# A change to a kernel

A Trainium2 kernel in raw Bass. Each change is traced through the code before it is run; then its result is given, and at the end why.

## The inputs

From the reference program:

~~~python
kernel_name = 'mk_perceiver_d2_seqx_r8_4eccc6'
~~~

The reference program's inputs, by name, type and shape:

~~~text
x: float32 [8, 32, 256]
ctx_2048: float32 [8, 512, 256]
mask_BxS2_bk0: bool [8, 512]
L0_attn_norm_w: float32 [256]
L0_attn_norm_b: float32 [256]
L0_attn_x_proj_w: float32 [256, 256]
L0_attn_dt_proj_w: float32 [256, 128]
L0_attn_dt_proj_b: float32 [256]
L0_attn_A_log: float32 [256, 64]
L0_attn_D_param: float32 [256]
L0_attn_out_proj_w: float32 [256, 256]
L0_ffn_gate_w: float32 [256, 64]
L0_ffn_bias: float32 [64]
L0_ffn_w_gate: float32 [64, 256, 96]
L0_ffn_w_up: float32 [64, 256, 96]
L0_ffn_w_down: float32 [64, 96, 256]
L0_ffn_ws_gate: float32 [256, 96]
L0_ffn_ws_up: float32 [256, 96]
L0_ffn_ws_down: float32 [96, 256]
L1_xattn_Wq: float32 [256, 256]
L1_xattn_bq: float32 [256]
L1_xattn_Wkv: float32 [256, 512]
L1_xattn_bkv: float32 [512]
L1_xattn_Wp: float32 [256, 256]
L1_xattn_bp: float32 [256]
L1_attn_W_in: float32 [1024, 256]
L1_attn_conv_w: float32 [512, 1, 4]
L1_attn_conv_b: float32 [512]
L1_attn_W_out: float32 [256, 512]
L1_attn_W_mlp1: float32 [1024, 256]
L1_attn_W_mlp2: float32 [256, 1024]
L1_ffn_gate_weight: float32 [16, 256]
L1_ffn_w_gate: float32 [16, 256, 176]
L1_ffn_w_up: float32 [16, 256, 176]
L1_ffn_w_down: float32 [16, 176, 256]
L1_ffn_ws_gate: float32 [256, 352]
L1_ffn_ws_up: float32 [256, 352]
L1_ffn_ws_down: float32 [352, 256]
~~~

## The kernel

This version passes the check below. Parts that the changes do not touch are left out, as marked.

~~~python
import concourse.bass as bass
from concourse import mybir
from contextlib import ExitStack
F32 = mybir.dt.float32
BF16 = mybir.dt.bfloat16
F16 = mybir.dt.float16
I32 = mybir.dt.int32
ALU = mybir.AluOpType
ACT = mybir.ActivationFunctionType
AX = mybir.AxisListType
ds = bass.ds
P = 128
B, L, D = 8, 32, 256
T = B * L
TC = T // P
KC = D // P
S = 512
# ... lines 18 to 22 left out
N = 64
# ... lines 24 to 37 left out
H, HD = 16, 16
# ... lines 39 to 41 left out
class Steps:
    def __init__(self, eng, sem):
        self.eng, self.sem, self.n = eng, sem, 0
    def __call__(self, ins):
        self.n += 1
        ins.then_inc(self.sem, 1)
        self.eng.wait_ge(self.sem, self.n)
class LayerNorm:
# ... lines 50 to 58 left out
    def vector(self, dve, step, out, in_, done=None, each=None):
# ... lines 60 to 66 left out
        nc.vector.tensor_scalar(self.ve[:, :], self.mv[:, :, 1], LN_EPS, None, ALU.add).then_inc(self.var_ready, 1)
# ... lines 68 to 81 left out
        else:
            last.then_inc(done, 1)
# ... lines 84 to 92 left out
def keep_warm(nc, g, bank, count, width=4):
    moving = g["onesb"][:, :].unsqueeze(1).to_broadcast([P, width, P])
    for _ in range(count):
        nc.tensor.matmul(bank[:, 0:width * P].rearrange("p (a b) -> p a b", a=width), g["identb"][:, :], moving,
                         start=True, stop=True)
# ... lines 98 to 103 left out
    def sem(name):
        return ctx.enter_context(nc.semaphore(name))
# ... lines 106 to 108 left out
    g["ident"] = sb("ident", [P, P])
# ... lines 110 to 112 left out
    g["before"] = sb("before_bf16", [P, P], BF16)
    g["zeros"] = sb("zeros", [P, P])
# ... lines 115 to 121 left out
def xattn0_stage(nc, d, g):
    ctx, sb, banks, sem = scope(nc)
    x, ident, identb = g["x"], g["ident"], g["identb"]
    with ctx:
# ... lines 126 to 139 left out
        ps = banks("a_psum")
        ln = LayerNorm(nc, sb, sem, "a_ln")
        chain = sem("a_dve_chain")
# ... lines 143 to 157 left out
        with nc.Block() as block:
# ... lines 159 to 172 left out
            def _(pool):
# ... lines 174 to 181 left out
                nc.gpsimd.affine_select(out=g["before"][:, :], in_=g["before"][:, :], compare_op=ALU.is_gt, fill=0.0,
                                        base=0, pattern=[[1, P]], channel_multiplier=-1).then_inc(consts, 1)
                pool.wait_ge(consts, 9)
            @block.vector
            def _(dve):
# ... lines 187 to 191 left out
                step(nc.vector.tensor_scalar(negm[:, :, :], mask[:, :, :], NEG, -NEG, ALU.mult, ALU.add))
                step(nc.vector.tensor_reduce(valid[:, :], mask[:, :, :], AX.X, ALU.max))
                for t in range(TC):
# ... lines 195 to 197 left out
                    step(nc.vector.tensor_tensor(sc[:, t, :], sc[:, t, :], negm[:, t, :], ALU.add))
                    nc.vector.tensor_reduce(nmax[:, t:t + 1], sc[:, t, :], AX.X, ALU.max,
                                            negate=True).then_inc(max_ready, 1)
                for t in range(TC):
                    dve.wait_ge(exp_ready, t + 1)
                    step(nc.vector.reciprocal(rden[:, t:t + 1], den[:, t:t + 1]))
                    step(nc.vector.tensor_tensor(rden[:, t:t + 1], rden[:, t:t + 1], valid[:, t:t + 1], ALU.mult))
                    dve.wait_ge(read_ready, t + 1)
                    step(nc.vector.scalar_tensor_tensor(x[:, t, :], ps[:, 6 + t, 0:D], rden[:, t:t + 1], x[:, t, :],
                                                        ALU.mult, ALU.add))
            @block.scalar
            def _(act):
                ln.scalar(act)
                act.wait_ge(xnT_psum, 1)
                nc.scalar.activation(xnT[:, :, :], ps[:, 7, :].rearrange("p (k t) -> p k t", k=KC),
                                     ACT.Copy).then_inc(xnT_ready, 1)
# ... lines 214 to 217 left out
                for t in range(TC):
                    act.wait_ge(expT_psum, t + 1)
                    nc.scalar.activation(exT[:, t, :, :], ps[:, 2 + t, :].rearrange("p (c q) -> p c q", q=P),
                                         ACT.Copy).then_inc(expT_ready, 1)
            @block.tensor
            def _(pe):
                pe.wait_ge(consts, 9)
                pe.wait_ge(xn_ready, 1)
                transpose_tokens(nc, ps[:, 7, :], xn, ident).then_inc(xnT_psum, 1)
# ... lines 227 to 235 left out
                for t in range(TC):
                    pe.wait_ge(exp_ready, t + 1)
                    for c in range(S // P):
                        last = nc.tensor.transpose(ps[:, 2 + t, c * P:(c + 1) * P], ex[:, t, c * P:(c + 1) * P],
                                                   ident[:, :])
# ... lines 241 to 247 left out
                            last = nc.tensor.matmul(ps[j * L:(j + 1) * L, 6 + t, 0:D], exT[:, t, c, j * L:(j + 1) * L],
                                                    ctxk[:, b * (S // P) + c, :], start=(c == 0), stop=(c == S // P - 1))
                    last.then_inc(read_ready, 1)
def scan_stage(nc, d, g):
    ctx, sb, banks, sem = scope(nc)
    x, ident = g["x"], g["ident"]
    DCH = D // P
# ... lines 255 to 261 stand in the diff
        outwT = sb("b_outwT", [P, KC, D])
        cols = sb("b_cols", [P, 4, DCH])
        A = sb("b_A", [P, DCH, N])
        z = sb("b_z", [P, TC, D])
        zn = sb("b_zn", [P, TC, D])
        znT = sb("b_znT", [P, KC, T])
        zDT = sb("b_zDT", [P, KC, T])
        drT = sb("b_drT", [P, T])
        dtT = sb("b_dtT", [P, DCH, T])
        dtxT = sb("b_dtxT", [P, DCH, T])
        dtx = sb("b_dtx", [P, TC, D])
        bc = sb("b_bc", [P, TC, 2 * N])
        cT = sb("b_cT", [N, T])
        bdiag = [sb(f"b_bdiag{t}", [P, N, P]) for t in range(TC)]
# ... lines 276 to 285 stand in the diff
        w_in = sem("b_w_in")
        zn_ready = sem("b_zn_ready")
        zT_psum = sem("b_zT_psum")
        znT_ready = sem("b_znT_ready")
        proj_psum = sem("b_proj_psum")
        drT_ready = sem("b_drT_ready")
        bc_ready = sem("b_bc_ready")
        dt_psum = sem("b_dt_psum")
        cT_psum = sem("b_cT_psum")
        cT_ready = sem("b_cT_ready")
        cT_stored = sem("b_cT_stored")
        cb_in = sem("b_cb_in")
        spe_ready = sem("b_spe_ready")
        spu_ready = sem("b_spu_ready")
        spl_ready = sem("b_spl_ready")
        dt_ready = sem("b_dt_ready")
# ... lines 302 to 308 stand in the diff
        dA_ready = sem("b_dA_ready")
# ... lines 310 to 316 stand in the diff
        yT_ready = sem("b_yT_ready")
        out_psum = sem("b_out_psum")
        spent_before = g["spent"]
# ... lines 320 to 340 stand in the diff
                for dst, name in ((xpT, "xprojT"), (dtwT, "dtwT"), (cols, "cols0"), (A, "A_log"), (outwT, "outwT")):
                    sp.dma_start(dst[:], d[name]).then_inc(w_in, 16)
                sp.wait_ge(cT_ready, 1)
                sp.dma_start(d["c_scratch"], cT[:, :]).then_inc(cT_stored, 16)
                sp.wait_ge(cT_stored, 16)
                src = d["c_scratch"].rearrange("(g n) t -> g (n t)", n=NT)
                for q in range(4):
                    part = slice(q * TILES // 4, (q + 1) * TILES // 4)
                    sp.dma_start(cb[:, part, :], src[part, :].partition_broadcast(P)).then_inc(cb_in, 16)
                    sp.wait_ge(cb_in, 16 * (q + 1))
            @block.gpsimd
            def _(pool):
                for spent in spent_before:
                    pool.sem_clear(spent)
                for s in range(2):
# ... lines 356 to 372 stand in the diff
                lnA.vector(dve, step, z, x)
                lnB.vector(dve, step, zn, z)
                nc.vector.tensor_copy(lnA.std[:, :], lnB.rstd[:, :]).then_inc(zn_ready, 1)
                dve.wait_ge(w_in, 80)
                dve.wait_ge(zT_psum, 1)
                for k in range(KC):
                    step(nc.vector.tensor_scalar(znT[:, k, :], ps[:, 0, k * T:(k + 1) * T], cols[:, 0, k:k + 1],
                                                 cols[:, 1, k:k + 1], ALU.mult, ALU.add))
                    step(nc.vector.tensor_scalar(zDT[:, k, :], ps[:, 1, k * T:(k + 1) * T], cols[:, 3, k:k + 1],
                                                 None, ALU.mult))
                nc.vector.tensor_copy(lnA.std[:, :], lnB.rstd[:, :]).then_inc(znT_ready, 1)
                dve.wait_ge(proj_psum, 1)
                nc.vector.tensor_copy(drT[:, :], ps[:, 2, 0:T]).then_inc(drT_ready, 1)
# ... lines 386 to 445 stand in the diff
                lnA.scalar(act)
                lnB.scalar(act)
                act.wait_ge(w_in, 80)
                astep(nc.scalar.activation(A[:, :, :], A[:, :, :], ACT.Exp))
                astep(nc.scalar.activation(A[:, :, :], A[:, :, :], ACT.Copy, scale=-1.0))
                act.wait_ge(dt_psum, 1)
                for k in range(DCH):
                    astep(nc.scalar.activation(sp_l[:, k, :], ps[:, 4, k * T:(k + 1) * T], ACT.Abs,
                                               bias=cols[:, 2, k:k + 1]))
# ... lines 455 to 477 stand in the diff
                pe.wait_ge(zn_ready, 1)
                transpose_tokens(nc, ps[:, 0, :], zn, ident)
                transpose_tokens(nc, ps[:, 1, :], z, ident).then_inc(zT_psum, 1)
                keep_warm(nc, g, ps[:, 7, :], 13)
                pe.wait_ge(znT_ready, 1)
                pe.wait_ge(w_in, 80)
                for k in range(KC):
                    nc.tensor.matmul(ps[:, 2, 0:T], xpT[:, k, 0:RANK], znT[:, k, :], start=(k == 0), stop=(k == KC - 1))
                for t in range(TC):
                    for k in range(KC):
                        last = nc.tensor.matmul(ps[:, 3, t * 2 * N:(t + 1) * 2 * N], znT[:, k, t * P:(t + 1) * P],
# ... lines 489 to 491 left out
                for k in range(DCH):
                    last = nc.tensor.matmul(ps[:, 4, k * T:(k + 1) * T], dtwT[:, k * P:(k + 1) * P], drT[:, :],
                                            start=True, stop=True)
                last.then_inc(dt_psum, 1)
                pe.wait_ge(bc_ready, 1)
                for t in range(TC):
# ... lines 498 to 556 stand in the diff
        self.shared, self.unroll = shared, unroll
    def parts(self, w, width):
        n = KC * width
        return (w[:, 0:n].rearrange("p (k f) -> p k f", k=KC), w[:, n:2 * n].rearrange("p (k f) -> p k f", k=KC),
                w[:, 2 * n:].rearrange("p (c m) -> p c m", m=D))
MOE1 = Moe("f", NG1, EPG1, W1, W1, 1)
def row_chunks(width):
    return [(c, min(P, width - c * P)) for c in range(-(-width // P))]
def route1_logits(nc, dve, step, r, sem_max):
    dve.wait_ge(r.logits_ready, 1)
    step(nc.vector.tensor_reduce(r.nmax[:, :], r.logits_psum, AX.X, ALU.max, negate=True))
    step(nc.vector.tensor_tensor(r.scores[:, :, :], r.logits_psum,
                                 r.nmax[:, :].unsqueeze(2).to_broadcast([P, TC, E1]), ALU.add))
    nc.vector.tensor_copy(r.logit[:, :, :], r.scores[:, :, :]).then_inc(sem_max, 1)
def route1(nc, dve, step, r, sem_exp, g):
    dve.wait_ge(sem_exp, 1)
    step(nc.vector.tensor_reduce(r.sum[:, :], r.scores[:, :, :], AX.X, ALU.add))
    step(nc.vector.reciprocal(r.sum[:, :], r.sum[:, :]))
    step(nc.vector.tensor_tensor(r.ext[:, :, 0:E1], r.scores[:, :, :],
                                 r.sum[:, :].unsqueeze(2).to_broadcast([P, TC, E1]), ALU.mult))
# ... lines 577 to 585 left out
PAIRS = GRP // 2
# ... lines 587 to 595 left out
def route0(nc, step, r, sem_sel, sem_w):
    step(nc.vector.tensor_tensor(r.ext[:, :, 0:E0], r.scores[:, :, :],
                                 r.bias[:, :].unsqueeze(1).to_broadcast([P, TC, E0]), ALU.add))
# ... lines 599 to 603 left out
    step(nc.vector.tensor_tensor(r.gext[:, :, 0:G0], r.m8[:, :, :, 0], r.m8[:, :, :, 1], ALU.add))
# ... lines 605 to 608 left out
    step(nc.vector.tensor_scalar(r.gneg[:, :, :], r.gmask[:, :, :], NEG, -NEG, ALU.mult, ALU.add))
    e4 = r.ext[:, :, 0:E0].rearrange("p t (q e) -> p t q e", q=G0)
    step(nc.vector.tensor_tensor(e4, e4, r.gmask[:, :, :].unsqueeze(3).to_broadcast([P, TC, G0, per]), ALU.mult))
    step(nc.vector.tensor_tensor(e4, e4, r.gneg[:, :, :].unsqueeze(3).to_broadcast([P, TC, G0, per]), ALU.add))
# ... lines 613 to 617 left out
    step(nc.vector.tensor_scalar(r.pos[:, :, :], r.sel[:, :, :], -FAR, FAR, ALU.mult, ALU.add))
# ... lines 619 to 624 left out
def moe0_stage(nc, d, g):
    ctx, sb, banks, sem = scope(nc)
    x, ident = g["x"], g["ident"]
    XT, GU, AT, ST, OUT, ACC = range(6)
    with ctx:
# ... lines 630 to 663 left out
        late = sb("w0_late", [P, 2, SLOT0])
        g["w0"] = g["w0"] + [late[:, s, :] for s in range(2)]
        ps = banks("c_psum")
# ... lines 667 to 671 left out
        out_psum = ps[:, OUT, :].rearrange("p (q c) -> p q c", q=PAIRS)
# ... lines 673 to 675 left out
        chain = sem("c_dve_chain")
# ... lines 677 to 710 left out
        with nc.Block() as block:
# ... lines 712 to 721 left out
            def _(pool):
                nc.gpsimd.memset(r.ext[:, :, E0:], NEG).then_inc(pads_ready, 1)
                nc.gpsimd.memset(r.gext[:, :, G0:], NEG).then_inc(pads_ready, 1)
                nc.gpsimd.iota(slot_i[:, :], [[1, CAP0]], base=0, channel_multiplier=0).then_inc(slots_ready, 1)
# ... lines 726 to 731 left out
                nc.gpsimd.tensor_tensor(xr[:, :, :], xn[:, :, :], xp[0][:, :, :], ALU.subtract).then_inc(rest_ready, 1)
                pool.wait_ge(part_ready, 2)
                pool.wait_ge(rest_ready, 1)
                nc.gpsimd.tensor_tensor(xp[2][:, :, :], xr[:, :, :], xp[1][:, :, :], ALU.subtract).then_inc(part_ready, 1)
# ... lines 736 to 746 left out
            def _(dve):
# ... lines 748 to 758 left out
                nc.vector.tensor_tensor(r.pos[:, :, :], r.pos[:, :, :], count_psum, ALU.add).then_inc(pos_ready, 1)
# ... lines 760 to 781 left out
                def keep_out(grp):
# ... lines 783 to 785 left out
                    nc.vector.tensor_copy(out[grp % 2][:, :, :], out_psum).then_inc(out_ready, 1)
# ... lines 787 to 800 left out
            def _(act):
                ln.scalar(act)
                act.wait_ge(xnT_done, 1)
                nc.scalar.activation(xnT[:, :, :], ps[:, OUT, :].rearrange("p (k t) -> p k t", k=KC),
                                     ACT.Copy).then_inc(xnT_ready, 1)
                act.wait_ge(xn_ready, 1)
                nc.scalar.activation(xp[0][:, :, :], xn[:, :, :], ACT.Copy).then_inc(part_ready, 1)
# ... lines 808 to 815 left out
                nc.scalar.activation(xp[1][:, :, :], xr[:, :, :], ACT.Copy).then_inc(part_ready, 1)
                act.wait_ge(shared_aT_done, 1)
                nc.scalar.activation(shared_aT[:, :, :], at_psum, ACT.Copy).then_inc(shared_aT_ready, 1)
                act.wait_ge(pads_ready, 6)
                def keep_gathered(grp):
# ... lines 821 to 823 left out
                    nc.scalar.activation(xT[grp % 2][:, :, 0:SLOTS], xt_psum, ACT.Copy).then_inc(xT_ready, 1)
# ... lines 825 to 829 left out
                def keep_aT(grp):
# ... lines 831 to 833 left out
                    nc.scalar.activation(aT[grp % 2][:, :, :], at_psum, ACT.Copy).then_inc(aT_ready, 1)
# ... lines 835 to 842 left out
            def _(pe):
                keep_warm(nc, g, ps[:, 7, :], 14)
                nc.tensor.matmul(ps[:, ACC, :].rearrange("p (a b) -> p a b", a=4), g["zeros"][:, :],
                                 g["zeros"][:, :].unsqueeze(1).to_broadcast([P, 4, P]), start=True, stop=False,
                                 skip_group_check=True)
                pe.wait_ge(xn_ready, 1)
                transpose_tokens(nc, ps[:, OUT, :], xn, ident).then_inc(xnT_done, 1)
# ... lines 850 to 860 left out
                for t in range(TC):
                    for u, part in ((0, gate_s), (1, up_s)):
                        at = t * GU0 + u * F0
# ... lines 864 to 878 left out
                    last = nc.tensor.matmul(count_psum[:, t, :], g["before"][:, :], r.selb[:, t, :], start=(t == 0), stop=True)
# ... lines 880 to 937 left out
                def add_back(grp):
                    pe.wait_ge(back_ready, grp + 1)
                    pe.wait_ge(out_ready, grp + 1)
                    for q in range(PAIRS):
                        for t in range(TC):
                            last = nc.tensor.matmul(acc[t], back[grp % 3][:, q, t * P:(t + 1) * P], out[grp % 2][:, q, :],
                                                    start=False, stop=(grp == NGRP - 1 and q == PAIRS - 1),
                                                    skip_group_check=True)
# ... lines 946 to 958 left out
def moe_stage(nc, d, g, moe):
    ctx, sb, banks, sem = scope(nc)
    x, ident = g["x"], g["ident"]
    nm = moe.name
    experts, top = E1, K1
    W, UN = moe.width, moe.unroll
    rc = row_chunks(W)
    rc_shared = row_chunks(moe.shared)
    with ctx:
# ... lines 968 to 986 left out
        ps = banks(nm + "_psum")
# ... lines 988 to 992 left out
        chain = sem(nm + "_dve_chain")
# ... lines 994 to 1020 left out
        with nc.Block() as block:
# ... lines 1022 to 1054 left out
            def _(act):
                ln.scalar(act)
                act.wait_ge(xnT_psum, 1)
                nc.scalar.activation(xnT[:, :, :], ps[:, 6, :].rearrange("p (k t) -> p k t", k=KC),
                                     ACT.Copy).then_inc(xnT_ready, 1)
# ... lines 1060 to 1089 left out
            def _(pe):
                keep_warm(nc, g, ps[:, 7, :], 17)
                pe.wait_ge(xn_ready, 1)
                transpose_tokens(nc, ps[:, 6, :], xn, ident).then_inc(xnT_psum, 1)
# ... lines 1094 to 1153 left out
def quantize_queries(nc, step, src, scaled, out, rest, s, rs, absmax, qs, done):
    f3, i3, q3, r3 = (a[:, :, :].rearrange("p t (h e) -> p (t h) e", e=HD) for a in (src, scaled, out, rest))
    axes = [P, TC * H, HD]
    step(nc.vector.tensor_reduce(absmax, f3, AX.X, ALU.max, apply_absolute_value=True))
# ... lines 1158 to 1173 left out
    nc.vector.tensor_copy(columns(2)[0], q3).then_inc(done, 1)
def kv_stage(nc, d, g):
    ctx, sb, banks, sem = scope(nc)
    x, ident, identb = g["x"], g["ident"], g["identb"]
    STEPS = NKC // KPS
    KEYS = KPS * P
    with ctx:
# ... lines 1181 to 1204 left out
        ps = banks("k_psum")
# ... lines 1206 to 1211 left out
        w_in = sem("k_w_in")
        bias_in = sem("k_bias_in")
        cT_in = [sem(f"k_ctxT_in{s}") for s in range(2)]
        chain = sem("k_dve_chain")
# ... lines 1216 to 1241 left out
        with nc.Block() as block:
            @block.sync
            def _(sp):
                sp.dma_start(bkv[:, :], d["bkv"]).then_inc(bias_in, 16)
                for dst, name in ((wq, "wq"), (bq, "bq"), (wkv, "wkv")):
                    sp.dma_start(dst[:], d[name]).then_inc(w_in, 16)
                for s in range(2):
                    sp.dma_start(cT[s][:, :, :], d["ctxT"][:, :, s * KEYS:(s + 1) * KEYS]).then_inc(cT_in[s], 16)
                def load(m, s, i, more):
                    if more:
# ... lines 1252 to 1255 left out
                        sp.dma_start(cT[s][:, :, :], d["ctxT"][:, :, ds(ahead, KEYS)]).then_inc(cT_in[s], 16)
                all_steps(sp, load)
            @block.vector
            def _(dve):
# ... lines 1260 to 1263 left out
                dve.wait_ge(w_in, 48)
# ... lines 1265 to 1275 left out
                def quantize_keys(m, s, i, more):
# ... lines 1277 to 1286 left out
                    nc.vector.tensor_tensor(i4, k4, rs4.unsqueeze(3).to_broadcast([P, KPS, H, HD]), ALU.mult).then_inc(k_read, 1)
# ... lines 1288 to 1290 left out
                    nc.vector.tensor_tensor(kq[s][:, :, :].rearrange("p c (h e) -> p (c h) e", e=HD), i3,
                                            sc[:, :].unsqueeze(2).to_broadcast([P, KPS * H, HD]), ALU.mult).then_inc(kq_ready, 1)
                    if isinstance(m, int) and m == STEPS - 1:
# ... lines 1294 to 1296 left out
                        nc.vector.tensor_tensor(rest[s][:, :, :], kq[s][:, :, :], parts[s][:, 0],
                                                ALU.subtract).then_inc(rest_ready, 1)
# ... lines 1299 to 1301 left out
                        nc.vector.tensor_tensor(parts[s][:, 2], rest[s][:, :, :], parts[s][:, 1],
                                                ALU.subtract).then_inc(part2_ready, 1)
# ... lines 1304 to 1313 left out
            def _(pool):
                nc.gpsimd.memset(bias_rows[:, :], 0.0).then_inc(bias_ready, 1)
                pool.wait_ge(bias_in, 16)
                for q in range(K_PARTS - 1):
                    pool.wait_ge(bias_ready, 2 + 2 * q)
                    nc.gpsimd.tensor_tensor(bias_rest[q][:, :], ([bkv] + bias_rest)[q][:, :], bias_part[q][:, :],
                                            ALU.subtract).then_inc(bias_ready, 1)
                pool.sem_inc(rest_ready, 2)
                def split(m, s, i, more):
# ... lines 1323 to 1325 left out
                    nc.gpsimd.tensor_tensor(rest[s][:, :, :], kq[s][:, :, :], parts[s][:, 0], ALU.subtract).then_inc(rest_ready, 1)
                    pool.wait_ge(part1_ready, m + 1)
                    nc.gpsimd.tensor_tensor(parts[s][:, 2], rest[s][:, :, :], parts[s][:, 1], ALU.subtract).then_inc(part2_ready, 1)
                all_steps(pool, split)
            @block.scalar
            def _(act):
# ... lines 1332 to 1334 left out
                nc.scalar.activation(bias_part[0][:, :], bkv[:, :], ACT.Copy).then_inc(bias_ready, 1)
                for q in range(1, K_PARTS):
                    act.wait_ge(bias_ready, 1 + 2 * q)
                    nc.scalar.activation(bias_part[q][:, :], bias_rest[q - 1][:, :], ACT.Copy).then_inc(bias_ready, 1)
                    if q == 1:
                        act.wait_ge(xnT_psum, 1)
                        nc.scalar.activation(xnT[:, :, :], ps[:, 4, :].rearrange("p (k t) -> p k t", k=KC),
                                             ACT.Copy).then_inc(xnT_ready, 1)
                act.wait_ge(bias_ready, 2 * K_PARTS)
                for q in range(K_PARTS):
                    row = slice(32 * q, 32 * q + 1)
                    nc.scalar.activation(bias_rows[row, :], bias_part[q][row, :], ACT.Copy).then_inc(bias_ready, 1)
# ... lines 1347 to 1349 left out
                def copy_values(m, s):
                    act.wait_ge(kv_psum, m + 1)
                    nc.scalar.activation(v[:, ds(m * KPS, KPS), :], psum_kv(s, 1), ACT.Copy).then_inc(v_read, 1)
                def copy_turned(m, s, i):
                    act.wait_ge(kT_psum, m + 3)
                    act.wait_ge(kT_stored[s], i * 16 + 16)
                    nc.scalar.activation(kT[s][:, :, :], psT[s], ACT.Copy).then_inc(kT_ready, 1)
                def store(m, s):
                    act.wait_ge(kT_ready, m + 3)
                    act.dma_start(g["kT_store"][:, :, ds(m * KEYS, KEYS)], kT[s][:, :, :]).then_inc(kT_stored[s], 16)
                def split(m, s, i, more):
                    act.wait_ge(kq_ready, m + 1)
                    act.wait_ge(kT_psum, m + 1)
                    nc.scalar.activation(parts[s][:, 0], kq[s][:, :, :], ACT.Copy).then_inc(part0_ready, 1)
# ... lines 1364 to 1370 left out
                    nc.scalar.activation(parts[s][:, 1], rest[s][:, :, :], ACT.Copy).then_inc(part1_ready, 1)
# ... lines 1372 to 1380 left out
            def _(pe):
# ... lines 1382 to 1384 left out
                transpose_tokens(nc, ps[:, 4, :], xn, ident).then_inc(xnT_psum, 1)
                pe.wait_ge(xnT_ready, 1)
                pe.wait_ge(w_in, 48)
# ... lines 1388 to 1392 left out
                def project(m, s, i):
                    pe.wait_ge(cT_in[s], i * 16 + 16)
                    pe.wait_ge(k_read, m + 1)
                    pe.wait_ge(v_read, m + 1)
                    for part in range(2):
                        cols = slice(part * D, (part + 1) * D)
                        for j in range(KPS):
                            for k in range(KC):
                                nc.tensor.matmul(psum_kv(s, part)[:, j, :], cT[s][:, k, j * P:(j + 1) * P], wkv[:, k, cols],
                                                 start=(k == 0), stop=False)
                            last = nc.tensor.matmul(psum_kv(s, part)[:, j, :], g["onesb"][0:K_PARTS * 32, :],
                                                    bias_rows[:, cols], start=False, stop=True)
                    last.then_inc(kv_psum, 1)
# ... lines 1406 to 1425 left out
def xattn1_stage(nc, d, g):
    ctx, sb, banks, sem = scope(nc)
    x, ident, identb = g["x"], g["ident"], g["identb"]
    QT = 4
    QUARTER = NK // QT
# ... lines 1431 to 1438 left out
    RING = tuple(j for j in BY_PE if j < 2) + ("values",) + tuple(j for j in BY_PE if j >= 2)
    TURN_BANK = 6
    with ctx:
# ... lines 1442 to 1467 left out
        ps = banks("d_psum")
        flat = ps[:, :, :].rearrange("p a b -> p (a b)")
        flatb = flat.bitcast(BF16)
        chain = sem("d_dve_chain")
        w_in = sem("d_w_in")
# ... lines 1473 to 1498 left out
        out_psum = sem("d_out_psum")
# ... lines 1500 to 1514 left out
        with nc.Block() as block:
            @block.sync
            def _(sp):
# ... lines 1518 to 1525 left out
                for dst, name in ((wp, "wp"), (bp, "bp")):
                    sp.dma_start(dst[:], d[name]).then_inc(w_in, 16)
# ... lines 1528 to 1542 left out
            def _(pool):
# ... lines 1544 to 1546 left out
                def scale_values(m, s):
                    cols = slice(m * HD, (m + 1) * HD)
                    if m >= 2:
                        pool.wait_ge(vh_ready, m - 1)
                    nc.gpsimd.tensor_tensor(vhf[s][:, :, :], g["v"][:, :, cols],
                                            rsv[:, cols].unsqueeze(1).to_broadcast([P, NKC, HD]), ALU.mult).then_inc(vhf_ready, 1)
                def round_head(m, s):
                    scale_values(m, s)
                    for j in range(APH):
# ... lines 1556 to 1562 left out
                        nc.gpsimd.tensor_scalar(tile_of(r, j), e[j], lift[t][:, f:f + 1], HALF_ULP_ONE, ALU.mult,
                                                ALU.add).then_inc(r_ready, 1)
# ... lines 1565 to 1567 left out
            def _(dve):
# ... lines 1569 to 1577 left out
                def value_scale():
                    dve.wait_ge(vall_ready, 1)
                    step(nc.vector.tensor_scalar(sv[:, :], vall[:, :], 1.0 / 127.0, 1e-8, ALU.mult, ALU.max))
                    nc.vector.reciprocal(rsv[:, :], sv[:, :]).then_inc(rsv_ready, 1)
                def search(m, j):
# ... lines 1583 to 1586 left out
                    if f == QT - 1:
                        dve.wait_ge(nm_ready, m * APH + (j + 1))
                        nc.vector.tensor_tensor_scan(mb[:, t, m, :], nm[:, t, m, :], log255[:, :], NEG, ALU.min,
                                                     ALU.add).then_inc(mb_ready, 1)
                def copy_even(m, j):
# ... lines 1592 to 1595 left out
                    nc.vector.tensor_scalar(pT[1 - m % 2][:, t, f * CPQ:(f + 1) * CPQ, :].rearrange("p c q -> p (c q)"),
                                            turn_tile(m, j), -HALF_ULP_ONE, None, ALU.add).then_inc(even_copied, 1)
# ... lines 1598 to 1621 left out
                nc.vector.tensor_tensor(dm[:, :, :, :], mb[:, :, :, QT - 1:QT].to_broadcast([P, TC, H, QT]), nm[:, :, :, :],
                                        ALU.subtract).then_inc(dm_ready, 1)
# ... lines 1624 to 1633 left out
                dve.wait_ge(w_in, 32)
                step(nc.vector.tensor_tensor(x[:, :, :], x[:, :, :], bp[:, :].unsqueeze(1).to_broadcast([P, TC, D]), ALU.add))
                dve.wait_ge(out_psum, 1)
                step(nc.vector.tensor_tensor(x[:, :, :], x[:, :, :], ps[:, 1, :].rearrange("p (t c) -> p t c", t=TC), ALU.add))
            @block.scalar
            def _(act):
                act.preload_act_table(ACT.Exp)
                for b in (0, 2):
                    act.wait_ge(qT_psum, b + 1)
                    nc.scalar.activation(qT[0:QROWS, b * HPB:(b + 1) * HPB, :],
                                         flatb[0:QROWS, b * HPB * T:(b + 1) * HPB * T]
                                         .rearrange("p (h t) -> p h t", h=HPB), ACT.Copy).then_inc(qTa_ready, 1)
# ... lines 1646 to 1656 left out
                def copy_odd(m, j):
# ... lines 1658 to 1661 left out
                    nc.scalar.activation(pT[1 - m % 2][:, t, f * CPQ:(f + 1) * CPQ, :].rearrange("p c q -> p (c q)"),
                                         turn_tile(m, j), ACT.Copy, bias=-HALF_ULP_ONE).then_inc(odd_copied, 1)
# ... lines 1664 to 1673 left out
                nc.scalar.activation(oT[:, :, :], ps[:, 0, :].rearrange("p (k t) -> p k t", k=KC),
                                     ACT.Copy).then_inc(oT_ready, 1)
            @block.tensor
            def _(pe):
# ... lines 1678 to 1687 left out
                def scores(m, j):
# ... lines 1689 to 1693 left out
                    for b in range(QUARTER // 512):
                        at = f * QUARTER + b * 512
# ... lines 1696 to 1698 left out
                def bank_free(m, use):
                    at = m * len(RING) + RING.index(use) - 2
# ... lines 1701 to 1747 left out
                transpose_tokens(nc, ps[:, 0, :], o, ident).then_inc(oT_psum, 1)
# ... lines 1749 to 1754 left out
                last.then_inc(out_psum, 1)
def rms_norm(nc, dve, step, out, in_, ss, root_ready, count, done):
# ... lines 1757 to 1760 left out
    nc.vector.tensor_tensor(out[:, :, :], in_[:, :, :], ss[:, :, 1:2].to_broadcast([P, TC, D]), ALU.mult).then_inc(done, 1)
def conv_stage(nc, d, g):
    ctx, sb, banks, sem = scope(nc)
    x, ident = g["x"], g["ident"]
    EC = INNER // P
    MC = MLP // P
    with ctx:
        w_in = g["w_inT"]
# ... lines 1769 to 1784 left out
        ps = banks("e_psum")
        ln = LayerNorm(nc, sb, sem, "e_ln")
        chain = sem("e_dve_chain")
# ... lines 1788 to 1799 left out
        out_psum = sem("e_out_psum")
# ... lines 1801 to 1916 left out
    ctx, sb, banks, sem = scope(nc)
# ... lines 1918 to 1925 left out
    ctx, sb, banks, sem = scope(nc)
# ... lines 1927 to 2013 left out
~~~

## The check

Each version is built for the chip and then run in the instruction-level simulator with its race detector on. The run must end, and the outputs must be finite and agree with the reference within bounds. A version can fail by a data race, a semaphore race, a deadlock, NaN or inf, wrong values, a read of memory that it has not written, or a refusal by the build. The simulator fills memory that was never written with NaN and refuses most reads of bytes that still belong to an earlier tile. The race detector takes semaphore waits and drains, with what follows from them, as order. Queue order serves between TensorE's matmuls and transposes, except in the row-tile case below; on another engine it does not order a compute instruction's write after an earlier compute instruction's read, whatever the distance. It also counts as data races, when nothing orders them, two engines on one PSUM bank and 32-partition quadrant, reads included; two matmuls from different row tiles of one tiling mode into one bank and quadrant; and two Pool instructions in which different Q7 cores both read or both write the same 16 partitions, the cores being counted from each operand's start partition. A wait on an engine's compute instruction covers its earlier compute instructions. Most reads of SBUF or PSUM bytes last written under another tensor's name are refused, padding included.

## Change 1, to the kernel above

~~~diff
--- before.py
+++ after.py
@@ -255,7 +255,9 @@
     NT = 4
     TILES = N // NT
     UN = 4
-    EDGES = (0, 2 * NT, N // 2, 13 * NT, N)
+    CHUNK = 2 * NT
+    POOLED = 10 * NT
+    SPARE = 3
     with ctx:
         xpT = sb("b_xprojT", [P, KC, D])
         dtwT = sb("b_dtwT", [P, D])
@@ -276,10 +278,11 @@
         cb = sb("b_cb", [P, TILES, TC * NT * P])
         dA = [sb(f"b_dA{s}", [P, TC * NT * P]) for s in range(2)]
         h = [sb(f"b_h{s}", [P, TC * NT * P]) for s in range(UN)]
-        sp_abs, sp_e, sp_u, sp_l, sp_z = (h[s][:, q * DCH * T:(q + 1) * DCH * T].rearrange("p (c t) -> p c t", c=DCH)
-                                          for s, q in ((0, 0), (0, 1), (1, 0), (1, 1), (2, 0)))
+        sp_relu, sp_z, sp_r, sp_q = (h[s][:, q * DCH * T:(q + 1) * DCH * T].rearrange("p (c t) -> p c t", c=DCH)
+                                     for s in range(2) for q in range(2))
         yT = sb("b_yT", [P, DCH, T])
         ps = banks("b_psum")
+        sp_e, sp_l, sp_u, sp_d = (ps[:, b, :].rearrange("p (c t) -> p c t", c=DCH) for b in range(4))
         lnA, lnB = LayerNorm(nc, sb, sem, "b_lnA"), LayerNorm(nc, sb, sem, "b_lnB")
         chain = sem("b_dve_chain")
         achain = sem("b_act_chain")
@@ -302,7 +305,6 @@
         dtxT_ready = sem("b_dtxT_ready")
         dtx_psum = sem("b_dtx_psum")
         dtx_ready = sem("b_dtx_ready")
-        diag_ready = sem("b_diag_ready")
         edges_ready = sem("b_edges_ready")
         A_ready = sem("b_A_ready")
         u_ready = sem("b_u_ready")
@@ -310,7 +312,7 @@
         h_ready = sem("b_h_ready")
         hc_ready = sem("b_hc_ready")
         pair_ready = sem("b_pair_ready")
-        late_diag_ready = sem("b_late_diag_ready")
+        pool_diag_ready = sem("b_pool_diag_ready")
         act_diag_ready = sem("b_act_diag_ready")
         y_added = sem("b_y_added")
         y_psum = sem("b_y_psum")
@@ -320,21 +322,15 @@
         g["spent"] = [zn_ready, zT_psum, znT_ready, proj_psum, drT_ready, bc_ready, dt_psum, cT_psum, cT_ready, spe_ready,
                       spu_ready, spl_ready, dt_ready, dtxT_ready, dtx_psum, dtx_ready, yT_ready, y_psum, out_psum,
                       y_added, pair_ready, hc_ready, h_ready, dA_ready, u_ready, A_ready,
-                      diag_ready, late_diag_ready, act_diag_ready, edges_ready, chain, achain, w_in,
+                      pool_diag_ready, act_diag_ready, edges_ready, chain, achain, w_in,
                       cT_stored, cb_in, lnA.var_ready, lnA.std_ready, lnB.var_ready, lnB.std_ready]
-        def tiles_of(eng, body):
-            for c in range(DCH):
-                base = c * TILES
-                with eng.Fori(0, TILES // UN - 1) as i:
-                    for s in range(UN):
-                        body(c, i * UN + s, i * UN + (base + s), s, True)
-                for s in range(UN):
-                    n = TILES - UN + s
-                    body(c, n, base + n, s, s < UN - 2)
-        def diagonal(eng, done, t, lo, hi):
+        def tiles_of(body):
+            for m in range(DCH * TILES):
+                body(m // TILES, m % TILES, m, m % UN)
+        def diagonals(t, lo, hi):
             axes = [P, hi - lo, P]
-            eng.tensor_tensor(bdiag[t][:, lo:hi, :], ident[:, :].unsqueeze(1).to_broadcast(axes),
-                              bc[:, t, lo:hi].unsqueeze(2).to_broadcast(axes), ALU.mult).then_inc(done, 1)
+            return nc.gpsimd.tensor_tensor(bdiag[t][:, lo:hi, :], ident[:, :].unsqueeze(1).to_broadcast(axes),
+                                           bc[:, t, lo:hi].unsqueeze(2).to_broadcast(axes), ALU.mult)
         with nc.Block() as block:
             @block.sync
             def _(sp):
@@ -356,17 +352,17 @@
                     edge = dA[s][:, :].rearrange("p (s t) -> p s t", t=L)[:, :, 0:1]
                     nc.gpsimd.memset(edge, 0.0).then_inc(edges_ready, 1)
                 pool.wait_ge(bc_ready, 1)
-                for lo, hi in (EDGES[1:3], EDGES[2:4]):
+                for lo in range(0, POOLED, CHUNK):
                     for t in range(TC):
-                        diagonal(nc.gpsimd, late_diag_ready, t, lo, hi)
-                def scale_by_c(c, n, m, s, more):
-                    if c == 0 and s == 0:
-                        pool.wait_ge(cb_in, n * (16 // UN) + 16)
+                        diagonals(t, lo, lo + CHUNK).then_inc(pool_diag_ready, 1)
+                def scale_by_c(c, n, m, s):
+                    if c == 0:
+                        pool.wait_ge(cb_in, n // (TILES // 4) * 16 + 16)
                     pool.wait_ge(h_ready, m + (UN + 1))
                     hv = h[s][:, :].rearrange("p (t n q) -> p t n q", t=TC, n=NT)
-                    cv = cb[:, ds(n, 1), :].rearrange("p o (n t q) -> p (o t) n q", t=TC, n=NT)
+                    cv = cb[:, n:n + 1, :].rearrange("p o (n t q) -> p (o t) n q", t=TC, n=NT)
                     nc.gpsimd.tensor_tensor(hv, hv, cv, ALU.mult).then_inc(hc_ready, 1)
-                tiles_of(pool, scale_by_c)
+                tiles_of(scale_by_c)
             @block.vector
             def _(dve):
                 step = Steps(dve, chain)
@@ -386,60 +382,50 @@
                 nc.vector.tensor_copy(bc[:, :, :], ps[:, 3, 0:T].rearrange("p (t n) -> p t n", t=TC)).then_inc(bc_ready, 1)
                 dve.wait_ge(cT_psum, 1)
                 nc.vector.tensor_copy(cT[:, :], ps[0:N, 5, 0:T]).then_inc(cT_ready, 1)
-                dve.wait_ge(bc_ready, 1)
-                for t in range(TC):
-                    diagonal(nc.vector, diag_ready, t, *EDGES[0:2])
+                dve.wait_ge(dt_psum, 1)
+                for k in range(DCH):
+                    step(nc.vector.tensor_scalar(sp_relu[:, k, :], ps[:, 4, k * T:(k + 1) * T], cols[:, 2, k:k + 1], 0.0,
+                                                 ALU.add, ALU.max))
                 dve.wait_ge(spe_ready, DCH)
-                nc.vector.tensor_scalar(sp_u[:, :, :], sp_e[:, :, :], 1.0, None, ALU.add).then_inc(spu_ready, 1)
+                nc.vector.tensor_scalar(sp_u, sp_e, 1.0, None, ALU.add).then_inc(spu_ready, 1)
                 dve.wait_ge(spu_ready, 1)
-                step(nc.vector.tensor_scalar(sp_abs[:, :, :], sp_u[:, :, :], 1.0, None, ALU.subtract))
-                step(nc.vector.tensor_scalar(sp_z[:, :, :], sp_abs[:, :, :], 0.0, None, ALU.is_equal))
-                step(nc.vector.tensor_tensor(sp_abs[:, :, :], sp_abs[:, :, :], sp_z[:, :, :], ALU.add))
-                step(nc.vector.reciprocal(sp_abs[:, :, :], sp_abs[:, :, :]))
+                step(nc.vector.tensor_scalar(sp_d, sp_u, 1.0, None, ALU.subtract))
+                step(nc.vector.tensor_scalar(sp_z, sp_d, 0.0, None, ALU.is_equal))
+                step(nc.vector.tensor_tensor(sp_d, sp_d, sp_z, ALU.add))
+                step(nc.vector.reciprocal(sp_r, sp_d))
                 dve.wait_ge(spl_ready, 1)
-                step(nc.vector.tensor_tensor(sp_abs[:, :, :], sp_abs[:, :, :], sp_l[:, :, :], ALU.mult))
-                step(nc.vector.tensor_tensor(sp_abs[:, :, :], sp_abs[:, :, :], sp_z[:, :, :], ALU.add))
-                step(nc.vector.tensor_tensor(sp_e[:, :, :], sp_e[:, :, :], sp_abs[:, :, :], ALU.mult))
-                for k in range(DCH):
-                    step(nc.vector.tensor_scalar(sp_z[:, k, :], ps[:, 4, k * T:(k + 1) * T], cols[:, 2, k:k + 1], 0.0,
-                                                 ALU.add, ALU.max))
-                nc.vector.tensor_tensor(dtT[:, :, :], sp_z[:, :, :], sp_e[:, :, :], ALU.add).then_inc(dt_ready, 1)
+                step(nc.vector.tensor_tensor(sp_d, sp_l, sp_r, ALU.mult))
+                step(nc.vector.tensor_tensor(sp_q, sp_d, sp_z, ALU.add))
+                step(nc.vector.tensor_tensor(sp_d, sp_e, sp_q, ALU.mult))
+                nc.vector.tensor_tensor(dtT[:, :, :], sp_d, sp_relu, ALU.add).then_inc(dt_ready, 1)
                 dve.wait_ge(dt_ready, 1)
                 nc.vector.tensor_tensor(dtxT[:, :, :], dtT[:, :, :], znT[:, :, :], ALU.mult).then_inc(dtxT_ready, 1)
                 dve.wait_ge(dtx_psum, 1)
                 nc.vector.tensor_copy(dtx[:, :, :], ps[:, 6, :].rearrange("p (t c) -> p t c", t=TC)).then_inc(dtx_ready, 1)
                 dve.wait_ge(dtx_ready, 1)
                 nc.vector.tensor_copy(lnA.std[:, :], lnB.rstd[:, :]).then_inc(h_ready, UN)
-                def scan(c, n, m, s, more):
+                def scan(m):
+                    s = m % UN
                     dve.wait_ge(u_ready, m + 1)
                     dve.wait_ge(dA_ready, m * NT + NT)
                     dve.wait_ge(y_added, m + 1)
                     nc.vector.tensor_tensor_scan(h[s][:, :], dA[s % 2][:, :], ps[:, 2 * (s % 2):2 * (s % 2) + 2, :]
                                                  .rearrange("p a b -> p (a b)"), 0.0, ALU.mult, ALU.add).then_inc(h_ready, 1)
-                def pair(c, n, m, s):
+                def pair(m, s):
                     dve.wait_ge(hc_ready, m + 1)
                     hv = h[s][:, :].rearrange("p (t n q) -> p t n q", t=TC, n=NT)
                     nc.vector.tensor_tensor(hv[:, :, 0:NT // 2], hv[:, :, 0:NT // 2], hv[:, :, NT // 2:NT],
                                             ALU.add).then_inc(pair_ready, 1)
-                def scan_ahead(c, n, m, s, more):
-                    if more:
-                        scan(c, n + 1, m + 1, (s + 1) % UN, True)
-                    pair(c, n, m, s)
-                for c in range(DCH):
-                    base = c * TILES
-                    if c == 0:
-                        scan(c, 0, base, 0, True)
-                    with dve.Fori(0, TILES // UN - 1) as i:
-                        for s in range(UN):
-                            scan_ahead(c, i * UN + s, i * UN + (base + s), s, True)
-                    for s in range(UN):
-                        n = TILES - UN + s
-                        scan_ahead(c, n, base + n, s, s < UN - 1 or c < DCH - 1)
-                for c in range(DCH):
-                    dve.wait_ge(y_psum, c + 1)
-                    nc.vector.tensor_copy(yT[:, c, :], ps[:, 4 + c, 0:T]).then_inc(yT_ready, 1)
+                def scan_ahead(c, n, m, s):
+                    if m + 1 < DCH * TILES:
+                        scan(m + 1)
+                    pair(m, s)
+                scan(0)
+                tiles_of(scan_ahead)
+                dve.wait_ge(y_psum, DCH)
+                nc.vector.tensor_copy(yT[:, DCH - 1, :], ps[:, 4 + DCH - 1, 0:T]).then_inc(yT_ready, 1)
                 dve.wait_ge(out_psum, 1)
-                step(nc.vector.tensor_tensor(x[:, :, :], x[:, :, :], ps[:, 6, :].rearrange("p (t c) -> p t c", t=TC), ALU.add))
+                step(nc.vector.tensor_tensor(x[:, :, :], x[:, :, :], ps[:, 6:8, 0:D], ALU.add))
             @block.scalar
             def _(act):
                 astep = Steps(act, achain)
@@ -455,23 +441,31 @@
                 for k in range(DCH):
                     nc.scalar.activation(sp_e[:, k, :], sp_l[:, k, :], ACT.Exp, scale=-1.0).then_inc(spe_ready, 1)
                 act.wait_ge(spu_ready, 1)
-                nc.scalar.activation(sp_l[:, :, :], sp_u[:, :, :], ACT.Ln).then_inc(spl_ready, 1)
+                nc.scalar.activation(sp_l, sp_u, ACT.Ln).then_inc(spl_ready, 1)
                 act.preload_act_table(ACT.Exp)
                 act.wait_ge(bc_ready, 1)
-                for t in range(TC):
-                    with act.Fori(EDGES[3], EDGES[4]) as n:
-                        nc.scalar.activation(bdiag[t][:, ds(n, 1), :], ident[:, :].unsqueeze(1), ACT.Copy,
-                                             scale=bc[:, t, ds(n, 1)]).then_inc(act_diag_ready, 1)
+                late = [(n, t) for n in range(POOLED, N) for t in range(TC)]
+                def diagonal(n, t):
+                    nc.scalar.activation(bdiag[t][:, n:n + 1, :], ident[:, :].unsqueeze(1), ACT.Copy,
+                                         scale=bc[:, t, n:n + 1]).then_inc(act_diag_ready, 1)
+                first = 2 * TC * NT
+                for n, t in late[:first]:
+                    diagonal(n, t)
                 act.wait_ge(dt_ready, 1)
                 act.wait_ge(edges_ready, 2)
-                def decay(c, n, m, s, more):
+                def decay(c, n, m, s):
                     act.wait_ge(h_ready, m + (UN - 1))
                     out = dA[s % 2][:, :].rearrange("p (t n b l) -> p t n b l", t=TC, n=NT, l=L)
                     src = dtT[:, c, :].rearrange("p (t b l) -> p t b l", t=TC, l=L)[:, :, :, 1:L]
                     for j in range(NT):
                         nc.scalar.activation(out[:, :, j, :, 1:L], src, ACT.Exp,
-                                             scale=A[:, c, ds(n * NT + j, 1)]).then_inc(dA_ready, 1)
-                tiles_of(act, decay)
+                                             scale=A[:, c, n * NT + j:n * NT + j + 1]).then_inc(dA_ready, 1)
+                    for at in late[first + m * SPARE:first + (m + 1) * SPARE]:
+                        diagonal(*at)
+                    if m == TILES + UN:
+                        act.wait_ge(y_psum, 1)
+                        nc.scalar.activation(yT[:, 0, :], ps[:, 4, 0:T], ACT.Copy).then_inc(yT_ready, 1)
+                tiles_of(decay)
             @block.tensor
             def _(pe):
                 keep_warm(nc, g, ps[:, 7, :], 18)
@@ -498,59 +492,53 @@
                     last = nc.tensor.transpose(ps[0:N, 5, t * P:(t + 1) * P], bc[:, t, N:2 * N], ident[:, :])
                 last.then_inc(cT_psum, 1)
                 pe.wait_ge(spl_ready, 1)
-                keep_warm(nc, g, ps[:, 7, :], 30)
+                keep_warm(nc, g, ps[:, 7, :], 20)
                 pe.wait_ge(dtxT_ready, 1)
                 for t in range(TC):
                     for k in range(DCH):
                         last = nc.tensor.transpose(ps[:, 6, t * D + k * P:t * D + (k + 1) * P],
                                                    dtxT[:, k, t * P:(t + 1) * P], ident[:, :])
                 last.then_inc(dtx_psum, 1)
+                for c in range(DCH):
+                    last = nc.tensor.matmul(ps[:, 4 + c, 0:T], ident[:, :], zDT[:, c, :], start=True, stop=False,
+                                            skip_group_check=True)
+                last.then_inc(y_added, UN)
                 pe.wait_ge(dtx_ready, 1)
-                pe.wait_ge(diag_ready, TC)
-                pe.wait_ge(cT_ready, 1)
-                def drive(c, n, m, s):
+                def drive(m):
+                    c, n, s = m // TILES, m % TILES, m % UN
+                    if c == 0 and n * NT < POOLED:
+                        pe.wait_ge(pool_diag_ready, (n * NT // CHUNK + 1) * TC)
+                    elif c == 0:
+                        pe.wait_ge(act_diag_ready, (n * NT + NT - POOLED) * TC)
                     for t in range(TC):
                         last = nc.tensor.matmul(ps[:, 2 * (s % 2) + t, :], dtx[:, t, c * P:(c + 1) * P],
-                                                bdiag[t][:, ds(n * NT, NT), :], start=True, stop=True)
+                                                bdiag[t][:, n * NT:n * NT + NT, :], start=True, stop=True)
                     last.then_inc(u_ready, 1)
-                def sum_states(c, n, m, s, more):
-                    if more:
+                def project(c):
+                    pe.wait_ge(yT_ready, c + 1)
+                    for t in range(TC):
+                        last = nc.tensor.matmul(ps[:, 6 + t, 0:D], yT[:, c, t * P:(t + 1) * P], outwT[:, c, :],
+                                                start=(c == 0), stop=(c == DCH - 1))
+                    return last
+                def sum_states(c, n, m, s):
+                    if m + 2 < DCH * TILES:
                         pe.wait_ge(h_ready, m + (UN + 1))
-                        nxt = c, n + 2
-                        if isinstance(n, int) and n + 2 >= TILES:
-                            nxt = c + 1, n + 2 - TILES
-                        drive(*nxt, m + 2, s)
+                        drive(m + 2)
+                    elif m + 2 == DCH * TILES:
+                        project(0)
                     pe.wait_ge(pair_ready, m + 1)
                     hv = h[s][:, :].rearrange("p (t n q) -> p n t q", t=TC, n=NT)
                     for j in range(NT // 2):
                         last = nc.tensor.matmul(ps[:, 4 + c, 0:T], ident[:, :], hv[:, j], start=False, stop=False,
                                                 skip_group_check=True)
                     last.then_inc(y_added, 1)
-                for c in range(DCH):
-                    base = c * TILES
-                    first = nc.tensor.matmul(ps[:, 4 + c, 0:T], ident[:, :], zDT[:, c, :], start=True, stop=False,
-                                             skip_group_check=True)
-                    if c == 0:
-                        first.then_inc(y_added, UN)
-                    if c == 0:
-                        for n in range(2):
-                            drive(c, n, base + n, n)
-                        pe.wait_ge(late_diag_ready, 2 * TC)
-                        pe.wait_ge(act_diag_ready, TC * (EDGES[4] - EDGES[3]))
-                    with pe.Fori(0, TILES // UN - 1) as i:
-                        for s in range(UN):
-                            sum_states(c, i * UN + s, i * UN + (base + s), s, True)
-                    for s in range(UN):
-                        n = TILES - UN + s
-                        sum_states(c, n, base + n, s, s < UN - 2 or c < DCH - 1)
-                    nc.tensor.matmul(ps[:, 4 + c, 0:T], g["zeros"][:, :], zDT[:, c, :], start=False, stop=True,
-                                     skip_group_check=True).then_inc(y_psum, 1)
-                pe.wait_ge(yT_ready, DCH)
-                for t in range(TC):
-                    for k in range(DCH):
-                        last = nc.tensor.matmul(ps[:, 6, t * D:(t + 1) * D], yT[:, k, t * P:(t + 1) * P], outwT[:, k, :],
-                                                start=(k == 0), stop=(k == DCH - 1))
-                last.then_inc(out_psum, 1)
+                    if n == TILES - 1:
+                        nc.tensor.matmul(ps[:, 4 + c, 0:T], g["zeros"][:, :], zDT[:, c, :], start=False, stop=True,
+                                         skip_group_check=True).then_inc(y_psum, 1)
+                for m in range(2):
+                    drive(m)
+                tiles_of(sum_states)
+                project(1).then_inc(out_psum, 1)
 class Moe:
     def __init__(self, name, groups, per, width, shared, unroll):
         self.name, self.groups, self.per, self.width = name, groups, per, width
~~~

### Trace

1. The diff in order, with T=256, TC=KC=DCH=2, N=64, NT=4, TILES=16, UN=4.
 - Constants: EDGES goes; CHUNK=8, POOLED=40 and SPARE=3 come in.
 - Softplus temporaries: sp_relu, sp_z, sp_r and sp_q are halves of h[0] and h[1]. sp_e, sp_l, sp_u and sp_d become PSUM banks 0, 1, 2 and 3.
 - Semaphores: diag_ready and late_diag_ready go, pool_diag_ready comes in, and the spent list follows.
 - tiles_of is unrolled to m=0..31 with integer indices.
 - Pool: five chunks of 8 diagonals for each t, then the C scaling with a cb_in wait at every c=0 tile.
 - DVE: no diagonals; the relu read of bank 4 moves early; the softplus chain runs through PSUM; yT copies only its last half; the output is read from banks 6:8.
 - ACT: Ln between banks, late diagonals spread over the decays, and yT[:, 0] copied at m=20.
 - PE: 20 warm-ups, both zDT seeds early, diagonal waits inside drive, and the projection split over banks 6 and 7.

2. Shapes and operands. A bank row is 512 fp32 and "(c t)" with c=2, t=256 fills it exactly. h[s] holds TC*NT*P = 1024 columns, so q=0 and q=1 take 0:512 and 512:1024. Could a DVE instruction take two PSUM inputs? sp_d with sp_z, sp_l with sp_r, sp_e with sp_q, and sp_d with sp_relu each pair one bank with one SBUF tile. The PSUM outputs are written through these fp32 views. The one-PSUM-input rule for VectorE in the Trainium skill's PSUM page is kept.

3. First writes of the new PSUM temporaries. ACT writes sp_l (bank 1) after `act.wait_ge(dt_psum, 1)`. Banks 0 and 1 held zn and z transposes, which DVE reads before its znT_ready increment, and PE waits znT_ready before the projections that lead to dt_psum. Banks 2 and 3 held the projections; DVE itself reads them before it writes sp_u and sp_d there, and those PE writes are covered by proj_psum. No unwritten bytes: sp_l is written by Abs, sp_e by Exp, sp_u and sp_d by DVE, each before its first read.

4. Who reads bank 4 now? PE fills it and does `last.then_inc(dt_psum, 1)`. ACT runs `act.wait_ge(dt_psum, 1)` and then `nc.scalar.activation(sp_l[:, k, :], ps[:, 4, k * T:(k + 1) * T], ACT.Abs, ...)` for k=0,1. DVE now runs `dve.wait_ge(dt_psum, 1)` and then `tensor_scalar(sp_relu[:, k, :], ps[:, 4, k * T:(k + 1) * T], ...)` for k=0,1. Both cover all 128 partitions.
 Does anything order the two? In the old text the relu came after `dve.wait_ge(spe_ready, DCH)` and spl_ready, hence after both Abs reads. Now the wait on spe_ready stands below the relu. The DVE waits just above it are cT_psum and dt_psum, both PE increments, and its earlier LayerNorm waits on ACT are met by increments made before Abs. The Abs instructions increment achain, on which only ACT waits. In the other direction, ACT's waits before Abs are its LayerNorm waits, w_in, achain and dt_psum; none follows a relu. The relu increments chain, which only DVE waits on.
 So two engines read one bank and quadrant with no order. The PSUM page of the Trainium skill says that a ScalarE read against a VectorE read of one bank and quadrant raises PSUM_COLLISION too. The check counts this as a data race, reads included.

5. A second place of the same kind: bank 2. DVE writes sp_u and does `.then_inc(spu_ready, 1)`. After `dve.wait_ge(spu_ready, 1)` DVE reads sp_u for `step(nc.vector.tensor_scalar(sp_d, sp_u, 1.0, None, ALU.subtract))`. After `act.wait_ge(spu_ready, 1)` ACT reads sp_u for `nc.scalar.activation(sp_l, sp_u, ACT.Ln)`. DVE waits on spl_ready only three instructions later. Both reads of bank 2 are released by the same increment and nothing puts one behind the other. With sp_u in SBUF this was harmless; in PSUM it is a conflict.

6. The other softplus accesses. DVE reads bank 0 after `spe_ready >= 2`, when both Exps are done, and ACT does not come back to bank 0. During Ln, ACT holds banks 1 and 2 while DVE's remaining work before spl_ready is on bank 3. Reading sp_l follows spl_ready. These are ordered.

7. PE against the new temporaries. drive(0) and drive(1) overwrite banks 0..3 after `pe.wait_ge(dtx_ready, 1)`, which DVE raises after dtT and dtxT. ACT's Ln is covered by DVE's spl_ready wait. The zDT seeds into banks 4 and 5 follow dtxT_ready, which covers relu, Abs (through spe_ready) and the cT copy. Closed.

8. Diagonals. drive(0) asks pool_diag_ready >= 2, drive(2) >= 4 and drive(9) >= (36//8+1)*2 = 10, the full Pool count. drive(10) asks act_diag_ready >= 8 and drive(15) >= 48. ACT emits 16 up front and three per decay: 25 after decay 2, 48 after decay 10, where only two remain. drive(15) is issued in sum_states(13), and decay(10) asks h_ready >= 13, which is scan(8). No cycle arises, and Pool and ACT write disjoint columns 0:40 and 40:64.

9. The ring. y_added starts at 4, so scan(4) waits for sum_states(0). drive(m+2) waits h_ready >= m+5, which is scan(m) done, so banks 0,1 and 2,3 alternate safely. decay(m) waits h_ready >= m+3, which is scan(m-2), before refilling dA[s % 2]. At m=31 scan_ahead issues no scan and sum_states no drive.

10. The tail. ACT at m=20 waits y_psum >= 1, raised after sum_states(15); that needs scans no later than 15, so no deadlock. DVE's yT copy waits y_psum >= 2, which follows PE's project(0) wait on yT_ready >= 1, so only ACT's increment can meet that wait. project writes banks 6 and 7 with one group each, c=0 starting and c=1 stopping; `ps[:, 6:8, 0:D]` matches x in shape [P, 2, 256].

11. Weighing. Index, count and value checks close. What remains is bank 4 (Abs against the moved relu) and, a little later, bank 2 (Ln against the subtract). Both are unordered by any semaphore on every schedule, and bank 4 comes first. The forecast is a data race by PSUM bank conflict between the scalar and vector engines.

Verdict before the run: it fails with a data race (chance of passing: 5 in 100).

### Result

The version failed with a data race.

~~~text
PsumBankConflict: PSUM bank conflict (core 0): DVE READ(b_psum) and the earlier Activation READ(b_psum) both use PSUM bank 4, partitions 0-31, and nothing orders them: the earlier instruction is Activation instruction #11 and engine DVE is only synchronized with Activation instructions through #8.
Prior Instruction I-666 : ACT Activation wait:S[b_dt_psum]>=1 out=[dt.float32@b_psum_set+512:[[4096, 128], [1, 256]]] in=[dt.float32@b_psum_set+2048:[[4096, 128], [1, 256]], dt.float32@b_cols_set+4:[[8, 128], [1, 1]], 1, 0] func=ActivationFunctionType.Abs  update:S[b_act_chain]++1
Current Instruction I-428 : DVE TensorScalarPtr wait:S[b_dt_psum]>=1 out=[dt.float32@b_h0_set:[[1024, 128], [1, 256]]] in=[dt.float32@b_psum_set+2048:[[4096, 128], [1, 256]], dt.float32@b_cols_set+4:[[8, 128], [1, 1]], 0] op0=AluOpType.add reverse0=False op1=AluOpType.max reverse1=False apply_transpose=False is_tensor_scalar_addr=False is_scalar_tensor_tensor=False is_tensor_tensor_scan=False negate_second_output=False  update:S[b_dve_chain]++1
~~~

## Trying a fix

Step 4 found the reported fault: ACT's Abs (Activation #11) and DVE's relu both read bank 4 on `b_dt_psum`, with DVE synchronized only through #8. Step 5 found the same slip in bank 2, between Ln and the subtract. Both pairs need an order.

~~~diff
--- before.py
+++ after.py
@@ -384,11 +384,11 @@
                 nc.vector.tensor_copy(cT[:, :], ps[0:N, 5, 0:T]).then_inc(cT_ready, 1)
                 dve.wait_ge(dt_psum, 1)
+                dve.wait_ge(spe_ready, DCH)
                 for k in range(DCH):
                     step(nc.vector.tensor_scalar(sp_relu[:, k, :], ps[:, 4, k * T:(k + 1) * T], cols[:, 2, k:k + 1], 0.0,
                                                  ALU.add, ALU.max))
-                dve.wait_ge(spe_ready, DCH)
-                nc.vector.tensor_scalar(sp_u, sp_e, 1.0, None, ALU.add).then_inc(spu_ready, 1)
+                step(nc.vector.tensor_scalar(sp_u, sp_e, 1.0, None, ALU.add))
+                nc.vector.tensor_scalar(sp_d, sp_u, 1.0, None, ALU.subtract).then_inc(spu_ready, 1)
                 dve.wait_ge(spu_ready, 1)
-                step(nc.vector.tensor_scalar(sp_d, sp_u, 1.0, None, ALU.subtract))
                 step(nc.vector.tensor_scalar(sp_z, sp_d, 0.0, None, ALU.is_equal))
                 step(nc.vector.tensor_tensor(sp_d, sp_d, sp_z, ALU.add))
~~~

`spe_ready` at 2 follows both Abs reads, so the relu then has bank 4 alone. `spu_ready` now rises on the subtract, so Ln reads bank 2 only after both DVE accesses; it still rises by exactly one. ACT's Exps wait on nothing from the relu, so no cycle forms. The remaining risk is a fault later in the unrolled ring, the spread diagonals or the split projection that the first conflict hid; the counts there close. Chance of passing: 88 in 100.

The patched version passed the check.

The run confirms that no reported fault is left on banks 4 and 2 or later; the patched version was not run on a chip. Both edits cure by order, but were tested only together, and no run reported bank 2. Given up are the relu's overlap with Abs and Exp and the subtract's with Ln. The relu now also delays `spu_ready`; by the lines it could stand below that increment, before the `spl_ready` wait.

## Why change 1 failed

The rule, from the stated check and the message, is that two engines in one PSUM bank and quadrant need an order, reads included. Before the change, `dve.wait_ge(spe_ready, DCH)` stood above the relu and covered both Abs reads, and sp_u lay in SBUF.

A chip can be harmed: the Trainium skill's PSUM page measures ScalarE-read against VectorE-read collisions as PSUM_COLLISION with mostly wrong data when the accesses overlap. This kernel on a chip is not run.

The trace in hindsight. The forecast before the change was run was right, and step 4 decided it. Step 10 is false in "that needs scans no later than 15": sum_states(15) waits `pair_ready` >= 16, and `scan_ahead` issues scan(16) before pair(15), so scan(16) is needed. Its conclusion stands, because ACT has issued decay(16) before its wait at m=20. The second fault, in step 5, was never reported and so not run on its own; by the lines it is real, and the patched version no longer has it. Step 6 passes over it where it puts DVE's remaining work before `spl_ready` on bank 3: the subtract reads bank 2 as well. Recounted and holding: 25 and 48 diagonals, `h_ready` >= 13 for decay(10).

To carry over. When a PSUM read moves up past a wait, or a temporary moves from SBUF into PSUM, list each bank's reads and writes on the tensor, scalar and vector engines and find what orders every pair from two different engines in one bank and quadrant, two reads included.
